# A change to a kernel

A Trainium2 kernel in raw Bass. Each change is traced through the code before it is run; then its result is given, and at the end why.

## The inputs

The reference program's inputs, by name, type and shape:

~~~text
x: float32 [4, 512, 256]
ctx_1024: float32 [4, 512, 256]
g_xattn: float32 [1]
g_ffn: float32 [1]
L0_xattn_Wq: float32 [256, 256]
L0_xattn_bq: float32 [256]
L0_xattn_Wk: float32 [256, 256]
L0_xattn_bk: float32 [256]
L0_xattn_Wv: float32 [256, 256]
L0_xattn_bv: float32 [256]
L0_xattn_Wo: float32 [256, 256]
L0_xattn_bo: float32 [256]
L0_ffn_w_router: float32 [256, 8]
L0_ffn_fc1_w: float32 [8, 256, 512]
L0_ffn_fc2_w: float32 [8, 256, 256]
L0_ffn_gate_w: float32 [256, 512]
L0_ffn_up_w: float32 [256, 512]
L0_ffn_down_w: float32 [512, 256]
~~~

## The kernel

This version passes the check below. Parts that the changes do not touch are left out, as marked.

~~~python
from contextlib import ExitStack
import concourse.bass as bass
from concourse import mybir
P = 128
ALU = mybir.AluOpType
ACT = mybir.ActivationFunctionType
AX = mybir.AxisListType
F32 = mybir.dt.float32
F32R = mybir.dt.float32r
U32 = mybir.dt.uint32
I32 = mybir.dt.int32
def flamingo_layer(nc, x, ctxT, g_xattn, g_ffn, WqT, bq, WkT, bk, WvT, bv, WoT, bo,
                   w_router, fc1_w, fc2_w, gate_w, up_w, down_w, out):
    B, S, D = x.shape
    H = 16
    DK = D // H
    T = B * S
    NT = T // P
    TB = S // P
    DC = D // P
# ... lines 21 to 25 left out
    G = 4
    NG = H // G
    GROUPS = B * NG
# ... lines 29 to 32 left out
    HALF = P // 2
    KS = TERMS * DK
    KM = KS + 2
    VW = 2 * DK
    VS = DK + 1
    VROW = (H - 1) * VS + VW
    UR = 32
# ... lines 40 to 44 left out
    UN = 3
    FIRST_MIXED = 2 * UN
# ... lines 47 to 52 left out
    TURNED = GROUPS - 2
    r_scr = nc.dram_tensor("o_scales", (TURNED, G, S), F32, kind="Internal").ap()
# ... lines 55 to 60 left out
    with ExitStack() as stack:
        def sb(name, shape, dt=F32):
            return stack.enter_context(nc.sbuf_tensor(name, shape, dt))
        def sem(name):
            return stack.enter_context(nc.semaphore(name))
        def sems(name, n):
            return [sem(f"{name}{i}") for i in range(n)]
        ident = sb("ident", [P, P])
        before = sb("before", [P, P])
        ones = sb("ones", [P, P])
        W = {n: sb(f"w_{n}", [P, DC, D]) for n in "qkvo"}
# ... lines 72 to 93 left out
        with nc.sbuf_tensor("QK", [P, 8192], F32R) as QK:
            pass
        R1 = sb("R1", [P, 8192])
        R2 = sb("R2", [P, 8192])
        R3 = sb("R3", [P, 8192])
        R4 = sb("R4", [P, NT * VROW + 1024])
        PS = stack.enter_context(nc.psum_tensor("PS", [P, 8, 512], F32))
        fc1 = R3[:, :].rearrange("p (c e n) -> p c e n", c=DC, e=E)
        XN = R2[:, 0:2048].rearrange("p (s t d) -> p s t d", s=2, t=TB)
        XNT = R2[:, 2048:4096].rearrange("p (s c n) -> p s c n", s=2, c=DC)
        CT = R2[:, 4096:6144].rearrange("p (s c n) -> p s c n", s=2, c=DC)
        QP = R3[:, 4096:8192].rearrange("p (j a n) -> p j a n", j=4, a=2)
        QS = [QK[:, 1024 * g:1024 * (g + 1)].rearrange("p (h n) -> p h n", h=2) for g in range(NG)]
# ... lines 107 to 112 stand in the diff
        mparts = sb("mparts", [2 * G * TB, 2, P])
        rden = sb("rden", [P, 2, TB, G])
        DENS = sb("DENS", [P, 2, G * TB])
        SCALE = sb("SCALE", [P, 2, G * TB])
        SCALES = W["v"][:, :, :].rearrange("p c d -> p (c d)")
        CTX = CH[:, :, :].rearrange("p t d -> p (t d)")[:, 24:24 + TURNED // 2 * S].rearrange("p (n s) -> p n s", s=S)
        LAST = W["k"][:, :, :].rearrange("p c d -> p (c d)").rearrange("p (q w) -> p q w", q=TB)
        CTT = R4[:, 0:512]
        H2T = R1[:, 0:4096].rearrange("p (c n) -> p c n", c=DC)
        SG = R2[:, 4096:5120].rearrange("p (s n) -> p s n", s=2)
        HS = R1[:, 4096:8192].rearrange("p (s c n) -> p s c n", s=2, c=IC)
        XG = R4[:, 3072:3072 + UN * DT].rearrange("p (s d) -> p s d", s=UN)
        XGT = R4[:, 768:1536].rearrange("p (s d) -> p s d", s=UN)
        HE = R4[:, 1536:2304].rearrange("p (s d) -> p s d", s=UN)
        HET = R4[:, 2304:3072].rearrange("p (s d) -> p s d", s=UN)
# ... lines 128 to 131 left out
        GA = R3[:, :].rearrange("p (t k d) -> p t k d", t=NT, k=2)
# ... lines 133 to 173 left out
        w_in = {n: sem(f"w_in_{n}") for n in ("q", "k", "v", "o", "router", "shared", "fc1", "fc2", "bias", "small")}
        x_in = sems("x_in", B)
        ct_in = sems("ct_in", 2)
        const_ready, consts, units_io = sem("const_ready"), sem("consts"), sem("units_io")
        fu1_dve, fu1_act, fu2_dve, fu2_act = (sem(n) for n in ("fu1_dve", "fu1_act", "fu2_dve", "fu2_act"))
        scaled = sem("scaled")
        ln_stats, ln_mv, ln_ve, ln_rstd = sem("ln_stats"), sem("ln_mv"), sem("ln_ve"), sem("ln_rstd")
        xn_ready, xt_done, xnt_ready = sem("xn_ready"), sem("xt_done"), sem("xnt_ready")
        qk_done, v_done = sem("qk_done"), sem("v_done")
        wq_scaled = sem("wq_scaled")
        high_ready, low_ready = sem("high_ready"), sem("low_ready")
        qp_out = sems("qp_out", 4)
        va_ready = sem("va_ready")
        bv_ready, bvo_done, bo_scaled = sem("bv_ready"), sem("bvo_done"), sem("bo_scaled")
        va_ones = sem("va_ones")
        ld_group = sems("ld_group", NG)
        kones = sem("kones")
# ... lines 191 to 197 stand in the diff
        ct_t, wo_done, x1_ready = (sem(n) for n in ("ct_t", "wo_done", "x1_ready"))
        ctt_ready, h2t_ready = sems("ctt_ready", DC), sems("h2t_ready", DC)
        wr_zero, lt_done, lt_ready = sem("wr_zero"), sem("lt_done"), sem("lt_ready")
        tg_bo_ready, x_biased = sem("tg_bo_ready"), sem("x_biased")
        h2_ready, h2_t, lg_done, lg_ready = (sem(n) for n in ("h2_ready", "h2_t", "lg_done", "lg_ready"))
        dve_route, chosen, ranked, placed = sem("dve_route"), sem("chosen"), sem("ranked"), sem("placed")
        counted, table_ready, gap_ready, exp_sc = sem("counted"), sem("table_ready"), sem("gap_ready"), sem("exp_sc")
        tokens_in, token_of, dest_ready, combined = (sem(n) for n in ("tokens_in", "token_of", "dest_ready", "combined"))
        zero_ready, zero_out, padded, scattered = sem("zero_ready"), sem("zero_out"), sem("padded"), sem("scattered")
        gu_done, silu_ready, hs_ready, down_done, base_ready = (sem(n) for n in ("gu_done", "silu_ready", "hs_ready", "down_done", "base_ready"))
        xg_in = sems("xg_in", UN)
        xg_t, xgt_ready, h1_done, se_ready, he_ready, he1 = (sem(n) for n in ("xg_t", "xgt_ready", "h1_done", "se_ready", "he_ready", "he1"))
        he_t, het_ready, y_done, y_ready = (sem(n) for n in ("he_t", "het_ready", "y_done", "y_ready"))
        y_out = sems("y_out", UN)
        ga_in = sems("ga_in", B)
        tile_ready, out_done = sem("tile_ready"), sem("out_done")
        block = stack.enter_context(nc.Block())
        def wait(eng, s, n):
            if not isinstance(n, int) or n > 0:
                eng.wait_ge(s, n)
        def mixed(j):
            return j in MIXED_AT
        def rows_in(j):
            return sum(16 * UP if mixed(i) else 16 for i in range(j % UN, j + 1, UN))
        def table_column(j):
# ... lines 223 to 228 stand in the diff
        def max_tile(n):
            i, m = divmod(n, G * TB)
            h, m = divmod(m, 2 * TB)
            qt, r = m // 2, m % 2
# ... lines 233 to 240 stand in the diff
        BE = B - 2
        COMBINED = ((0, 0, 0, 8), (2, 2, 2, 2))
        TAIL = TB * GROUPS - 6
        WARM = 16
        USERS = [("wo", 0, 0), ("wo", 0, 1), ("wo", 1, 0), ("wo", 1, 1), ("h2_t", 0, 0), ("h2_t", 0, 1), ("wo", 2, 0),
                 ("router", 0, 0), ("wo", 2, 1), ("h2_t", 1, 0), ("h2_t", 1, 1), ("rank", 0, 0), ("router", 1, 0),
                 ("ctx_t", 3, 1), ("rank", 1, 0), ("wo", 3, 0), ("wo", 3, 1), ("h2_t", 2, 0), ("h2_t", 2, 1),
                 ("router", 2, 0), ("rank", 2, 0), ("h2_t", 3, 0), ("h2_t", 3, 1), ("router", 3, 0), ("rank", 3, 0),
                 ("count", 0, 0)]
        def bank(kind, b, part=0):
            return 4 + USERS.index((kind, b, part)) % 3
        def gu_bank(n, k):
# ... lines 253 to 272 left out
        def ctt(b, c):
            n = DC * b + c
            return CTX[:, n, :] if n < TURNED // 2 else CTT
# ... lines 276 to 278 left out
        def _(sp):
# ... lines 280 to 301 left out
            def load_group(i, pieces=range(UNIT)):
                b, g = divmod(i, NG)
                if i >= NG:
                    for r in range(2):
                        sp.wait_ge(st_done[r], G // 2 * TB * (i - NG + 1))
# ... lines 307 to 309 left out
                for piece in pieces:
                    t, r = divmod(piece, 2)
                    at = slice(HALF * r + t * DK, HALF * r + (t + 1) * DK)
                    sp.dma_start(QS[g][at, :, :].bitcast(F32),
                                 q_scr[b, Q_PART[t], rows, :].rearrange("(h r d) n -> r d h n", r=2, d=DK)[r])\
                      .then_inc(ld_group[g], 16)
                    sp.dma_start(KST[g][at, :, :].bitcast(F32),
                                 k_scr[b, K_PART[t], rows, :].rearrange("(h r d) n -> r d h n", r=2, d=DK)[r])\
                      .then_inc(ld_group[g], 16)
            def load_max(i):
                sp.wait_ge(m_ready, TB * (i + 1))
                for part in range(2):
# ... lines 322 to 328 stand in the diff
                sp.dma_start(r_scr[i].rearrange("j (q n) -> (j q) n", n=G * TB), SCALE[:, i % 2, :]).then_inc(scale_out[i % 2], 16)
            def load_scale(i):
                sp.wait_ge(scale_out[i % 2], times(i))
                if i == 0:
                    sp.wait_ge(v_done, 2 * B)
                wait(sp, ctx_scaled, i // 2)
                sp.dma_start(SCALES[64 * (i % 2):64 * (i % 2 + 1), :],
                             r_scr[i].unsqueeze(1).to_broadcast([G, DK, S])).then_inc(scale_in[i % 2], 16)
            def load_expert(e):
                e = slice(e, e + 1)
                for c in range(DC):
                    sp.dma_start(fc1[:, c, e, :], fc1_w[e, c * P:(c + 1) * P, :].rearrange("e p n -> p e n"))\
# ... lines 341 to 344 left out
            EXPERTS_AT = {GROUPS - NG: (0,), GROUPS - 2: (1, 2)}
# ... lines 346 to 355 left out
            for i in range(GROUPS):
                if i and (i + 3) % NG == 0 and i + 3 < GROUPS:
                    parts_stored((i + 3) // NG)
                if 0 < i and i + 3 < GROUPS:
                    load_group(i + 3, range(0, UNIT - 2))
                if i + 1 < GROUPS:
                    load_max(i + 1)
                if 0 < i and i + 3 < GROUPS:
                    load_group(i + 3, range(UNIT - 2, UNIT))
                if 0 <= i - 1 < TURNED:
                    load_sums(i - 1)
                if 0 <= i - 2 < TURNED:
                    store_scale(i - 2)
                if 0 <= i - 3 < TURNED:
                    load_scale(i - 3)
                if i == GROUPS - NG + 1:
                    for t_, src in ((wgate, gate_w), (wup, up_w), (wdown, down_w)):
                        sp.dma_start(t_[:, :, :], src.rearrange("(c p) n -> p c n", p=P)).then_inc(w_in["shared"], 16)
                    sp.wait_ge(wr_zero, 1)
                    sp.dma_start(wr[:, :, 0:E], w_router.rearrange("(c p) n -> p c n", p=P)).then_inc(w_in["router"], 16)
                if i == 4:
                    parts_stored(B - 1)
                for e in EXPERTS_AT.get(i, ()):
                    load_expert(e)
                if i == GROUPS - 1:
                    sp.wait_ge(zero_ready, 3)
                    sp.dma_start(slot_x[E * CAP:ROWS, :].rearrange("(n p) d -> p n d", p=P),
# ... lines 383 to 388 stand in the diff
            unit_rows = [sp.alloc_register(f"unit_rows_{g}") for g in range(UP)]
            def rows_at(register, count, last):
                return bass.ds(sp.snap(register, min_val=0, max_val=last - count), count)
            sp.wait_ge(table_ready, 1)
            for e in range(E):
                sp.reg_load(pad_row[e], pad[0:1, e:e + 1])
                sp.dma_start(slot_x[rows_at(pad_row[e], UR, E * CAP), :], ZERO[0:UR, :]).then_inc(padded, 16)
            sp.wait_ge(table_ready, 3)
            for u in range(UN):
                sp.reg_load(load_row[u], row[0:1, u:u + 1])
            sp.wait_ge(zero_out, 16)
            sp.wait_ge(padded, 16 * E)
# ... lines 401 to 430 left out
            for n in range((NT - TB) // 2):
                b, h = divmod(n, 2)
# ... lines 433 to 440 left out
        def _(pool):
# ... lines 442 to 465 left out
            nc.gpsimd.memset(VA[:, :, :], 1.0).then_inc(va_ones, 1)
# ... lines 467 to 474 left out
            for g in range(NG):
                nc.gpsimd.memset(KST[g][:, :, :].bitcast(F32), 1.0).then_inc(kones, 1)
# ... lines 477 to 494 left out
            def scale_context(n):
                for h in range(2):
                    pool.wait_ge(ctx_in[h], 16 * G * (n + 1))
                    pool.wait_ge(scale_in[h], 16 * (n + 1))
                nc.gpsimd.tensor_tensor(CTX[:, n, :], CTX[:, n, :], SCALES, ALU.mult).then_inc(ctx_scaled, 1)
# ... lines 500 to 509 left out
            for g in range(UP):
                pool.wait_ge(units_io, 2 + g)
                nc.gpsimd.iota(unit_at[UR * g:UR * (g + 1), :], [[UP, MIXED]], base=g, channel_multiplier=0,
                               allow_small_or_imprecise_dtypes=True).then_inc(units_io, 1)
            pool.wait_ge(units_io, 2 + UP)
            nc.gpsimd.iota(unit_io[:, 0, :], [[1, UP * MIXED]], base=0, channel_multiplier=0,
                           allow_small_or_imprecise_dtypes=True).then_inc(units_io, 1)
            nc.gpsimd.iota(unit_io[:, 1, :], [[UR, UP * MIXED]], base=0, channel_multiplier=0,
                           allow_small_or_imprecise_dtypes=True).then_inc(units_io, 1)
            pool.wait_ge(units_io, 4 + UP)
            pool.wait_ge(xn_ready, NT)
            pool.wait_ge(tg_bo_ready, 1)
# ... lines 522 to 538 stand in the diff
            scatter(1, (0, 1))
            rstd_second(3)
            scatter(1, (2, 3))
            for b in range(2, B):
                scatter(b)
            for j in range(SLOTS):
                pool.wait_ge(dest_ready, j + 1)
                pool.wait_ge(y_ready, j + 1)
                nc.gpsimd.indirect_dma_start(token_y, bass.IndirectOffsetOnAxis(ap=dest[:, j:j + 1], axis=0),
                                             YE[:, j % UN, :], None).then_inc(y_out[j % UN], 16)
        @block.scalar
        def _(act):
# ... lines 551 to 554 left out
            def v_copy(b, h):
                act.wait_ge(v_done, 2 * b + h + 1)
                at = slice(b * TB + 2 * h, b * TB + 2 * h + 2)
                nc.scalar.copy(VA[:, at, 0:H * VS].rearrange("p t (h w) -> p t h w", w=VS)[:, :, :, 0:DK],
# ... lines 559 to 569 left out
            def xnt_copy(b):
                if b >= 2:
                    act.wait_ge(qk_done, 4 * (b - 1))
                for c in range(DC):
                    act.wait_ge(xt_done, 2 * b + c + 1)
                    nc.scalar.copy(XNT[:, b % 2, c, :], PS[:, c, :]).then_inc(xnt_ready, 1)
# ... lines 576 to 586 left out
            for b in range(B):
# ... lines 588 to 592 left out
                if b + 2 < B:
                    load_context(b + 2)
                if b == 0:
                    xnt_copy(0)
                    v_copy(1, 0)
                if 0 < b < B - 1:
                    xnt_copy(b + 1)
                first_part(b, 2)
                first_part(b, 3)
                if b == 0:
                    xnt_copy(1)
                if b == 0:
# ... lines 605 to 618 stand in the diff
            for i in range(GROUPS):
                for kt in range(TB):
                    for j in range(G):
# ... lines 622 to 634 stand in the diff
                if n >= 2:
                    act.wait_ge(hs_ready, n - 1)
                nc.scalar.activation(SG[:, n % 2, :], PS[:, gu_bank(n, 0), :], ACT.Silu).then_inc(silu_ready, 1)
            silu(0, 0)
            silu(0, 1)
            h2t_first(2)
            silu(0, 2)
            silu(0, 3)
            h2t_first(3)
            for b in range(1, BE):
                for c in range(IC):
                    silu(b, c)
                if b == 1:
                    act.wait_ge(gap_ready, 1)
                    nc.scalar.activation(sc[:, 1, :], sc[:, 0, :], ACT.Exp).then_inc(exp_sc, 1)
            act.wait_ge(xg_t, 1)
            nc.scalar.copy(XGT[:, 0, :], PS[:, 0, 0:D]).then_inc(xgt_ready, 1)
            def hidden_copy(j, u):
                act.wait_ge(he_t, j + 1)
                nc.scalar.copy(HET[:, u, :], PS[:, 4, 0:IE]).then_inc(het_ready, 1)
# ... lines 655 to 657 left out
            def unit_first(m, c):
# ... lines 659 to 663 left out
                for r, g in zip(fu_act, (2, 3)):
                    nc.scalar.copy(FU1[:, g, c:c + 1, :], fc1[:, c, unit_expert(r), :]).then_inc(fu1_act, 1)
            def unit_second(m):
                act.wait_ge(y_done, MIXED_AT[m] - UN + 1)
                for r, g in zip(fu_act, (2, 3)):
                    for c in range(IE // P):
                        nc.scalar.copy(FU2[:, g, c:c + 1, :], fc2[:, c, unit_expert(r), :]).then_inc(fu2_act, 1)
            for j in range(SLOTS):
# ... lines 672 to 675 left out
                if j + 1 < SLOTS:
                    act.wait_ge(xg_t, j + 2)
                    nc.scalar.copy(XGT[:, (u + 1) % UN, :], PS[:, 0, 0:D]).then_inc(xgt_ready, 1)
                if j:
                    hidden_copy(j - 1, (j - 1) % UN)
                m, at = divmod(j - (FIRST_MIXED - UN), UN)
                if 0 <= m < MIXED:
                    if at < DC:
                        unit_first(m, at)
# ... lines 685 to 691 left out
        def _(dve):
            def layernorm(b, n0):
# ... lines 694 to 700 left out
                nc.vector.tensor_scalar(var_eps[:, sl], mv[:, sl, 1], EPS, None, ALU.add).then_inc(ln_ve, 1)
# ... lines 702 to 707 left out
            def one_max(n):
                i, _, at = max_tile(n)
                dve.wait_ge(smax_done[n % 2], n // 2 + 1)
                nc.vector.tensor_reduce(nmax[:, i % 2, at:at + 1], PS[:, smax_bank(n), :], AX.X,
# ... lines 712 to 716 left out
            def two_max(n):
                i, _, at = max_tile(n)
                for r in range(2):
                    dve.wait_ge(smax_done[r], n // 2 + 1)
                nc.vector.tensor_reduce(nmax[:, i % 2, at:G * TB:G * TB // 2], PS[:, smax_bank(n):smax_bank(n) + 2, :], AX.X,
# ... lines 722 to 728 left out
            def turn_max(i):
# ... lines 730 to 732 left out
                for k in range(TB):
                    at = slice(32 * k, 32 * (k + 1))
                    nc.vector.transpose(mparts[:, i % 2, at], nmax_parts[at, i % 2, :, :].rearrange("p a n -> p (a n)"))\
                      .then_inc(m_ready, 1)
            def rest(b, j):
                dve.wait_ge(high_ready, 4 * b + j + 1)
                nc.vector.scalar_tensor_tensor(out=QP[:, j, 1, :], in0=PS[:, qk_bank(b, j), :],
                                               scalar=bias_sc[:, 1 - j // 2, j % 2:j % 2 + 1], in1=QP[:, j, 0, :],
                                               op0=ALU.add, op1=ALU.subtract).then_inc(low_ready, 1)
# ... lines 742 to 780 left out
            def denominators(i):
                dve.wait_ge(ot_t, i - TURNED + 1)
                if i >= TURNED + 2:
                    dve.wait_ge(ctx_ready, i - TURNED - 1)
                o = PS[:, 7, :].rearrange("p (q h w) -> p q h w", q=TB, h=G)
                nc.vector.reciprocal(rden[:, i % 2, :, :], o[:, :, :, DK]).then_inc(rden_ready, 1)
            def head_out(i):
                dve.wait_ge(rden_ready, i - TURNED + 1)
                o = PS[:, 7, :].rearrange("p (q h w) -> p q h w", q=TB, h=G)
                nc.vector.tensor_tensor(
                    LAST[:, :, (i - TURNED) * G * DK:(i - TURNED + 1) * G * DK].rearrange("p q (h w) -> p q h w", h=G),
                    o[:, :, :, 0:DK], rden[:, i % 2, :, :].unsqueeze(3).to_broadcast([P, TB, G, DK]),
                    ALU.mult).then_inc(ctx_ready, 1)
            def bias_row():
                dve.wait_ge(bo_scaled, 1)
                dve.wait_ge(bvo_done, 1)
                nc.vector.scalar_tensor_tensor(out=tg_bo[:, :], in0=PS[:, 3, 0:D], scalar=tg[:, 0:1], in1=tg_bo[:, :],
                                               op0=ALU.mult, op1=ALU.add).then_inc(tg_bo_ready, 1)
# ... lines 799 to 801 left out
            def residual(b, halves=(0, 1)):
                dve.wait_ge(x_biased, TB * (b + 1))
                for h in halves:
                    dve.wait_ge(wo_done, 2 * b + h + 1)
                    tt = slice(b * TB + 2 * h, b * TB + 2 * h + 2)
                    nc.vector.scalar_tensor_tensor(out=X[:, tt, :], in0=PS[:, bank("wo", b, h), :].rearrange("p (t d) -> p t d", t=2),
                                                   scalar=tg[:, 0:1], in1=X[:, tt, :], op0=ALU.mult, op1=ALU.add)\
# ... lines 809 to 812 left out
            def h2t_second(b):
                dve.wait_ge(h2_t, 2 * b + 2)
                for r in range(2):
                    dve.wait_ge(st_done[r], G // 2 * TB * (GROUPS - 1 + b // 2))
# ... lines 817 to 834 left out
            def shared_out(b, h):
                dve.wait_ge(down_done, 2 * b + h + 1)
                tt = slice(b * TB + 2 * h, b * TB + 2 * h + 2)
                nc.vector.scalar_tensor_tensor(out=X[:, tt, :], in0=PS[:, 6 + h, :].rearrange("p (t d) -> p t d", t=2),
                                               scalar=tg[:, 1:2], in1=X[:, tt, :], op0=ALU.mult, op1=ALU.add)\
                    .then_inc(base_ready, 1)
            def shared_tile(t):
                dve.wait_ge(down_done, 2 * (B - 1) + t + 1)
                nc.vector.scalar_tensor_tensor(out=X[:, NT - TB + t, :], in0=PS[:, down_bank(B - 1, t), 0:D],
                                               scalar=tg[:, 1:2], in1=X[:, NT - TB + t, :], op0=ALU.mult, op1=ALU.add)\
# ... lines 845 to 855 left out
            def choose(b):
# ... lines 857 to 865 left out
                step(nc.vector.tensor_tensor(OHS[:, sl, :], OH[:, sl, 0, :], OH[:, sl, 1, :], ALU.add))
                for t in tiles:
                    ins = nc.vector.tensor_tensor(PRE[:, t + 1, :], PRE[:, t, :], OHS[:, t, :], ALU.add)
# ... lines 869 to 873 left out
            def place(b):
                sl = slice(b * TB, (b + 1) * TB)
                dve.wait_ge(ranked, b + 1)
                step(nc.vector.tensor_tensor(RK[:, :, :], PS[:, bank("rank", b), 0:TB * E].rearrange("p (t e) -> p t e", t=TB),
                                             ecap[:, :].unsqueeze(1).to_broadcast([P, TB, E]), ALU.add))
                step(nc.vector.tensor_tensor(PM[:, sl, :, :], OH[:, sl, :, :],
                                             RK[:, :, :].unsqueeze(2).to_broadcast([P, TB, 2, E]), ALU.mult))
                step(nc.vector.tensor_reduce(posf[:, sl, :], PM[:, sl, :, :], AX.X, ALU.add))
                nc.vector.tensor_copy(pos[:, sl, :], posf[:, sl, :]).then_inc(placed, 1)
                dve.wait_ge(placed, b + 1)
            def tabulate():
# ... lines 885 to 888 left out
                nc.vector.tensor_tensor(pad[:, :], PS[0:1, bank("count", 0), 0:E], ecap[0:1, :], ALU.add).then_inc(table_ready, 1)
                step(nc.vector.tensor_reduce(tl[:, 0, :], cnt_gt[:, :, :], AX.X, ALU.add))
                many([nc.vector.scalar_tensor_tensor(out=rest_of[:, :], in0=tl[:, 0, :], scalar=-float(P), in1=total,
                                                     op0=ALU.mult, op1=ALU.add),
                      nc.vector.tensor_scalar(hop[:, 0, :], tl[0:1, 0, :], -float(P), float(CAP), ALU.mult, ALU.add)])
                summed(tl)
                step(nc.vector.tensor_tensor(ge[:, 0, 0:WHOLE, :], io40[:, :].unsqueeze(2).to_broadcast([P, WHOLE, E]),
                                             tl[:, 3, :].unsqueeze(1).to_broadcast([P, WHOLE, E]), ALU.is_ge))
                many([nc.vector.tensor_tensor(ge[0:1, 1, 0:WHOLE, :], ge[0:1, 0, 0:WHOLE, :],
                                              hop[:, 0, :].unsqueeze(1).to_broadcast([1, WHOLE, E]), ALU.mult),
                      nc.vector.tensor_reduce(eidf[:, 0:WHOLE], ge[:, 0, 0:WHOLE, :], AX.X, ALU.add)])
                step(nc.vector.tensor_reduce(rowf[:, 0:WHOLE], ge[0:1, 1, 0:WHOLE, :], AX.X, ALU.add))
                nc.vector.scalar_tensor_tensor(out=row[:, :], in0=io40[0:1, :], scalar=float(P), in1=rowf[:, 0:WHOLE],
                                               op0=ALU.mult, op1=ALU.add).then_inc(table_ready, 1)
                nc.vector.tensor_scalar(eid[:, :], eidf[0:1, 0:WHOLE], float(E - 1), None, ALU.min).then_inc(table_ready, 1)
            def summed(rows):
                for n, d in enumerate((1, 2, 4)):
                    many([nc.vector.tensor_copy(rows[:, n + 1, 0:d], rows[:, n, 0:d]),
                          nc.vector.tensor_tensor(rows[:, n + 1, d:E], rows[:, n, d:E], rows[:, n, 0:E - d], ALU.add)])
            def tabulate_units():
# ... lines 909 to 913 left out
                many([nc.vector.tensor_reduce(un[:, 1, :], rest_gt[:, :, :], AX.X, ALU.add),
                      nc.vector.tensor_copy(taken[:, 0:1], capped[:, 0:1]),
                      nc.vector.tensor_tensor(taken[:, 1:E], capped[:, 1:E], capped[:, 0:E - 1], ALU.subtract)])
                step(nc.vector.scalar_tensor_tensor(out=un[:, 2, :], in0=tl[:, 0, :], scalar=float(UP), in1=un[:, 1, :],
                                                    op0=ALU.mult, op1=ALU.add))
                step(nc.vector.scalar_tensor_tensor(out=un[:, 0, :], in0=taken[:, 0:E], scalar=-1.0 / UR, in1=un[:, 2, :],
                                                    op0=ALU.mult, op1=ALU.add))
                many([nc.vector.tensor_scalar(hop[:, 1, :], un[0:1, 0, :], -float(UR), float(CAP), ALU.mult, ALU.add),
                      nc.vector.tensor_tensor(hop[:, 2, :], taken[0:1, 1:E + 1], taken[0:1, 0:E], ALU.subtract)])
                step(nc.vector.tensor_tensor(hop[:, 0, :], hop[:, 1, :], hop[:, 2, :], ALU.add))
                summed(un)
# ... lines 925 to 928 left out
                many([nc.vector.tensor_reduce(eidf[:, WHOLE:SLOTS], gem[:, :, :], AX.X, ALU.add),
                      nc.vector.tensor_reduce(ueidf[:, :], ge[0:1, 0, :, :], AX.X, ALU.add),
                      nc.vector.tensor_tensor(ge[0:1, 1, :, :], ge[0:1, 0, :, :],
                                              hop[:, 0, :].unsqueeze(1).to_broadcast([1, UP * MIXED, E]), ALU.mult)])
                step(nc.vector.tensor_reduce(rowf[:, :], ge[0:1, 1, :, :], AX.X, ALU.add))
                nc.vector.scalar_tensor_tensor(out=unit_row[:, :], in0=rowf[:, :], scalar=taken[0:1, 0:1],
                                               in1=unit_io[:, 1, :], op0=ALU.add, op1=ALU.add).then_inc(table_ready, 1)
# ... lines 936 to 961 left out
            for i in range(GROUPS):
                for kt in range(TB):
                    t = smax_schedule(i, kt)
                    for h in range(2):
                        if t is not None:
                            two_max(TB * t + 2 * h)
                        if kt == 1 and h == 1 and i + 1 < GROUPS:
                            split_max(i + 1)
                        if kt == 2 and h == 0 and i + 1 < GROUPS:
                            turn_max(i + 1)
                        if kt == 1 and h == 0 and 0 <= i - 2 < TURNED:
                            scale_of(i - 2)
                        if kt == 1 and h == 0 and i > TURNED:
                            denominators(i - 1)
                        if kt == 1 and h == 1 and i > TURNED:
                            head_out(i - 1)
                    tail(TB * i + kt - TAIL)
            logits_turned(1)
            denominators(GROUPS - 1)
            head_out(GROUPS - 1)
# ... lines 982 to 1012 left out
            def scales():
                dve.wait_ge(exp_sc, 1)
                step(nc.vector.tensor_scalar(sc[:, 2, :], sc[:, 1, :], 1.0, None, ALU.add))
# ... lines 1016 to 1024 left out
            def destination(j):
                u = j % UN
                dve.wait_ge(xg_in[u], rows_in(j))
                nc.vector.scalar_tensor_tensor(out=destf[:, j:j + 1], in0=XG[:, u, D + 1:DT], scalar=eidf[:, table_column(j):table_column(j) + 1],
                                               in1=XG[:, u, D:D + 1], op0=ALU.not_equal, op1=ALU.add).then_inc(token_of, 1)
# ... lines 1030 to 1049 left out
            for j in range(SLOTS):
                it, u = divmod(j, UN)
# ... lines 1052 to 1062 left out
                m, at = divmod(j - (FIRST_MIXED - UN), UN)
                if 0 <= m < MIXED:
                    if at < DC:
                        unit_first(m, at)
# ... lines 1067 to 1070 left out
            def combine(t):
                dve.wait_ge(ga_in[t // TB], 16)
                dve.wait_ge(base_ready, 2 * min(t // TB + 1, B - 1))
                nc.vector.scalar_tensor_tensor(out=X[:, t, :], in0=GA[:, t, 0, :], scalar=scg[:, 0, t:t + 1],
                                               in1=X[:, t, :], op0=ALU.mult, op1=ALU.add).then_inc(combined, 1)
                dve.wait_ge(combined, t + 1)
                nc.vector.scalar_tensor_tensor(out=X[:, t, :], in0=GA[:, t, 1, :], scalar=scg[:, 1, t:t + 1],
                                               in1=X[:, t, :], op0=ALU.mult, op1=ALU.add).then_inc(tile_ready, 1)
# ... lines 1079 to 1093 left out
        def _(pe):
            mm = nc.tensor.matmul
            pe.wait_ge(consts, 1)
            for _ in range(WARM):
                mm(PS[:, 7, 0:P], ones[:, :], ones[:, :], start=True, stop=True)
            pe.wait_ge(consts, 3)
            def rows_transpose(b):
                for c in range(DC):
# ... lines 1102 to 1105 left out
                    for t in range(TB):
                        last = nc.tensor.transpose(PS[:, c, t * P:(t + 1) * P], XN[:, b % 2, t, c * P:(c + 1) * P], ident[:, :])
                    last.then_inc(xt_done, 1)
            def scores_for_max(n):
                i, (h, r, qt), _ = max_tile(n)
                b, g = divmod(i, NG)
                if n % (G * TB) == 0:
                    pe.wait_ge(ld_group[g], 16 * 2 * UNIT * (b + 1))
                at = slice(HALF * r, HALF * r + KS)
                if n == 0:
                    pe.wait_ge(va_ready, 4)
                if n == 1:
                    pe.wait_ge(va_ready, 5)
                if n == 7:
                    pe.wait_ge(xnt_ready, 2 * B)
                if n == 14:
                    pe.wait_ge(low_ready, 4 * (B - 1))
                if n == 15:
                    pe.wait_ge(va_ready, 7)
                wait(pe, max_ready, max_user(n))
# ... lines 1126 to 1133 stand in the diff
                    scores_for_max(next(early))
            def value_rows(b, h, tiles=(0, 1)):
                pe.wait_ge(w_in["v"], 16)
                pe.wait_ge(ct_in[b % 2], 16 * (b // 2 + 1))
                if (b, h) in ((1, 0), (2, 0), (3, 0)):
                    pe.wait_ge(va_ready, (2, 3, 5)[b - 1])
                if b >= 2 and h == 1:
                    pe.wait_ge(xnt_ready, 2 * b + 1)
                if b == B - 1 and h == 0:
                    pe.wait_ge(max_ready, 6)
                for t in (2 * h + n for n in tiles):
                    for c in range(DC):
                        last = mm(PS[:, v_bank(b, h), (t % 2) * D:(t % 2 + 1) * D], CT[:, b % 2, c, t * P:(t + 1) * P],
                                  W["v"][:, c, :], start=(c == 0), stop=(c == DC - 1))
                    if t % 2:
                        last.then_inc(v_done, 1)
                    early_scores(EARLY_V[b][t])
            def chunk(b, j):
# ... lines 1152 to 1164 left out
                for c in range(DC):
                    last = mm(PS[:, qk_bank(b, j), :], w[:, c, (j % 2) * P:(j % 2 + 1) * P], src[:, b % 2, c, :],
                              start=(c == 0), stop=(c == DC - 1))
                last.then_inc(qk_done, 1)
# ... lines 1169 to 1177 left out
            chunk(0, 3)
            rows_transpose(1)
            value_rows(1, 1)
            for b in range(1, B):
                if b > 1:
                    value_rows(b, 0)
                    value_rows(b, 1)
                chunk(b, 0)
                chunk(b, 1)
                if b + 1 < B:
                    rows_transpose(b + 1)
                chunk(b, 2)
# ... lines 1190 to 1207 stand in the diff
                    last = nc.tensor.transpose(PS[:, 7, qt * P:(qt + 1) * P], OT[i % 2][:, qt * P:(qt + 1) * P], ident[:, :])
                last.then_inc(ot_t, 1)
            def bank_free(kind, b, part=0):
                n = USERS.index((kind, b, part))
                if n < 3:
                    pe.wait_ge(max_ready, maxima(G * TB * GROUPS))
                    return
                kind, b, part = USERS[n - 3]
                if kind == "ctx_t":
                    pe.wait_ge(ctt_ready[part], 1)
                if kind == "wo":
                    pe.wait_ge(x1_ready, 2 * b + part + 1)
# ... lines 1220 to 1225 left out
            def last_transpose():
                pe.wait_ge(ctx_ready, GROUPS - TURNED)
                bank_free("ctx_t", B - 1, 1)
                for t in range(TB):
                    last = nc.tensor.transpose(PS[:, bank("ctx_t", B - 1, 1), t * P:(t + 1) * P], LAST[:, t, :], ident[:, :])
                last.then_inc(ct_t, 1)
            def out_projection(b, halves=(0, 1)):
                pe.wait_ge(w_in["o"], 16)
                pe.wait_ge(ctx_scaled, min(DC * (b + 1), TURNED // 2))
                if b == B - 1:
                    pe.wait_ge(ctt_ready[1], 1)
                for h in halves:
                    bank_free("wo", b, h)
                    for t in range(2):
                        for c in range(DC):
                            last = mm(PS[:, bank("wo", b, h), t * D:(t + 1) * D],
                                      ctt(b, c)[:, (2 * h + t) * P:(2 * h + t + 1) * P],
                                      W["o"][:, c, :], start=(c == 0), stop=(c == DC - 1))
                    last.then_inc(wo_done, 1)
            def h2_transpose(b):
                pe.wait_ge(h2_ready, TB * (b + 1))
                for c in range(DC):
                    bank_free("h2_t", b, c)
                    for t in range(TB):
                        last = nc.tensor.transpose(PS[:, bank("h2_t", b, c), t * P:(t + 1) * P],
                                                   CH[:, b * TB + t, c * P:(c + 1) * P], ident[:, :])
                    last.then_inc(h2_t, 1)
            def router(b):
# ... lines 1254 to 1257 left out
                for t in range(TB):
                    for c in range(DC):
                        last = mm(PS[32 * t:32 * (t + 1), bank("router", b), 0:P], wr[:, c, :],
                                  H2T[:, c, b * S + t * P:b * S + (t + 1) * P],
                                  start=(c == 0), stop=(c == DC - 1), tile_position=(0, 32 * t))
                last.then_inc(lt_done, 1)
# ... lines 1264 to 1266 left out
            def rank(b):
                sl = slice(b * TB, (b + 1) * TB)
                at = PS[:, bank("rank", b), 0:TB * E]
                pe.wait_ge(chosen, b + 1)
                bank_free("rank", b)
                mm(at, before[:, :], OHS[:, sl, :].rearrange("p t e -> p (t e)"), start=True, stop=False)
                mm(at, ones[:, :], PRE[:, sl, :].rearrange("p t e -> p (t e)"), start=False, stop=True).then_inc(ranked, 1)
            def bias_product():
# ... lines 1275 to 1277 left out
                for c in range(DC):
                    last = mm(PS[:, 3, 0:D], bv_wide[:, c, :], W["o"][:, c, :], start=(c == 0), stop=(c == DC - 1))
                last.then_inc(bvo_done, 1)
# ... lines 1281 to 1295 left out
                if n == 5:
                    rank(0)
                    router(1)
            bias_product()
            early_scores(2)
            pe.wait_ge(consts, 9)
            for i in range(GROUPS):
                b, g = divmod(i, NG)
                pe.wait_ge(m_in[i % 2], 32 * (i // 2 + 1))
                if i < NG:
                    pe.wait_ge(kones, g + 1)
                def scores(kt, j):
# ... lines 1308 to 1318 stand in the diff
                    mx = [lambda n=TB * s + qt: scores_for_max(n) for qt in range(TB)] if s is not None else \
                        [lambda: None] * TB
                    scores(kt, 0)
                    scores(kt, 1)
                    mx[0]()
                    mx[1]()
                    scores(kt, 2)
                    mx[2]()
                    mx[3]()
                    scores(kt, 3)
                    if kt:
                        values(i, kt - 1)
                    elif i:
                        values(i - 1, TB - 1)
                    if kt == 1 and i > TURNED:
                        out_transpose(i - 1)
                    tail(TB * i + kt - TAIL)
            values(GROUPS - 1, TB - 1)
            def gate_or_up(b, c, k):
                n = IC * b + c
                if k == 0:
                    if n == 0:
# ... lines 1341 to 1347 stand in the diff
                    if n >= 2:
                        pe.wait_ge(hs_ready, n - 1)
                w = (wgate, wup)[k]
                for d in range(DC):
                    last = mm(PS[:, gu_bank(n, k), :], w[:, d, c * P:(c + 1) * P], H2T[:, d, b * S:(b + 1) * S],
                              start=(d == 0), stop=(d == DC - 1))
                if k == 1:
                    last.then_inc(gu_done, 1)
            def gate_up(b, c):
                gate_or_up(b, c, 0)
                gate_or_up(b, c, 1)
            def down_part(b, c, t):
# ... lines 1360 to 1362 left out
                last = mm(PS[:, down_bank(b, t), half * D:(half + 1) * D], HS[:, b % 2, c, t * P:(t + 1) * P],
                          wdown[:, c, :], start=(c == 0 and half == 0), stop=(c == IC - 1), skip_group_check=True)
                if c == IC - 1 and (t % 2 or b == B - 1):
                    last.then_inc(down_done, 1)
            def down(b, open_parts=0):
                for c in range(IC):
                    pe.wait_ge(hs_ready, IC * b + c + 1)
                    if b == 0:
                        pe.wait_ge(ctx_ready, GROUPS - TURNED)
# ... lines 1372 to 1374 left out
            def count():
                pe.wait_ge(placed, B)
                bank_free("count", 0)
                mm(PS[:, bank("count", 0), 0:E], ones[:, :], PRE[:, NT, :], start=True, stop=True).then_inc(counted, 1)
            assert BE == 2 and IC == 4
            gate_or_up(0, 0, 0)
            out_transpose(GROUPS - 1)
# ... lines 1382 to 1419 left out
            def transpose_rows(j):
# ... lines 1421 to 1423 left out
                for c in range(DC):
                    last = nc.tensor.transpose(PS[:, 0, c * P:(c + 1) * P], XG[:, u, c * P:(c + 1) * P], ident[:, :])
                last.then_inc(xg_t, 1)
            def transpose_hidden(j):
# ... lines 1428 to 1430 left out
                for c in range(IE // P):
                    last = nc.tensor.transpose(PS[:, 4, c * P:(c + 1) * P], HE[:, u, c * P:(c + 1) * P], ident[:, :])
                last.then_inc(he_t, 1)
            def first_product(j):
# ... lines 1435 to 1437 left out
                if mixed(j):
# ... lines 1439 to 1441 left out
                    for c in range(DC):
                        for g in range(UP):
                            last = mm(PS[UR * g:UR * (g + 1), 1 + u, :], XGT[:, u, c * P + UR * g:c * P + UR * (g + 1)],
                                      FU1[:, g, c, :], start=(c == 0), stop=(c == DC - 1), tile_position=(0, UR * g))
                else:
                    e = expert_of(expert1[u])
                    for c in range(DC):
                        last = mm(PS[:, 1 + u, :], XGT[:, u, c * P:(c + 1) * P], fc1[:, c, e, :],
                                  start=(c == 0), stop=(c == DC - 1))
                last.then_inc(h1_done, 1)
            def second_product(j):
# ... lines 1453 to 1455 left out
                if mixed(j):
# ... lines 1457 to 1459 left out
                    for c in range(IE // P):
                        for g in range(UP):
                            last = mm(PS[UR * g:UR * (g + 1), 5 + u, 0:D], HET[:, u, c * P + UR * g:c * P + UR * (g + 1)],
                                      FU2[:, g, c, :], start=(c == 0), stop=(c == IE // P - 1), tile_position=(0, UR * g))
                else:
                    e = expert_of(expert2[u])
                    for c in range(IE // P):
                        last = mm(PS[:, 5 + u, 0:D], HET[:, u, c * P:(c + 1) * P], fc2[:, c, e, :],
                                  start=(c == 0), stop=(c == IE // P - 1))
                last.then_inc(y_done, 1)
# ... lines 1470 to 1507 left out
def kernel(**inputs):
# ... lines 1509 to 1512 left out
    B, S, D = a['x'].shape
# ... lines 1514 to 1532 left out
~~~

## The check

Each version is built for the chip and then run in the instruction-level simulator with its race detector on. The run must end, and the outputs must be finite and agree with the reference within bounds. A version can fail by a data race, a semaphore race, a deadlock, NaN or inf, wrong values, a read of memory that it has not written, or a refusal by the build. The simulator fills memory that was never written with NaN and refuses most reads of bytes that still belong to an earlier tile.

## Change 1, to the kernel above

~~~diff
--- before.py
+++ after.py
@@ -107,6 +107,7 @@
         KST = [QK[:, 4096 + 1024 * g:4096 + 1024 * (g + 1)].rearrange("p (h n) -> p h n", h=2) for g in range(NG)]
         PT = R2[:, :].rearrange("p (k h n) -> p k h n", k=TB, h=G)
         VA = R4[:, 0:NT * VROW].rearrange("p (t w) -> p t w", t=NT)
+        PART = [R3[:, 2560 + 512 * n:2560 + 512 * (n + 1)] for n in range(TB - 1)]
         OT = [R4[:, NT * VROW + 512 * i:NT * VROW + 512 * (i + 1)] for i in range(2)]
         nmax = sb("nmax", [P, 2, G * TB])
         nmax_parts = sb("nmax_parts", [P, 2, 2, G * TB])
@@ -191,7 +192,8 @@
         smax_done, max_ready = sems("smax_done", 2), sem("max_ready")
         high_max, split_ready, m_ready = sem("high_max"), sem("split_ready"), sem("m_ready")
         m_in = sems("m_in", 2)
-        st_done, exp_done, pv_done, ot_ready = sems("st_done", 2), sem("exp_done"), sem("pv_done"), sem("ot_ready")
+        summed = sem("summed")
+        st_done, exp_done, pv_done, sums_out = sems("st_done", 2), sem("exp_done"), sem("pv_done"), sem("sums_out")
         ot_t, rden_ready, ctx_ready = sem("ot_t"), sem("rden_ready"), sem("ctx_ready")
         ctx_in, den_in, scale_out = sems("ctx_in", 2), sems("den_in", 2), sems("scale_out", 2)
         scale_ready, scale_in, ctx_scaled = sem("scale_ready"), sems("scale_in", 2), sem("ctx_scaled")
@@ -223,6 +225,7 @@
             return WHOLE + MIXED_AT.index(j) if mixed(j) else WHOLE_AT.index(j)
         def units(m):
             return range(UP * m, UP * (m + 1))
+        STEPS = GROUPS * TB
         EARLY = 6 * G
         EARLY_V = ((0, 0, 0, 0), (0, 0, 0, 0), (0, 0, 0, 0), (1, 1, 2, 2))
         EARLY_J = ((0, 0, 0, 0), (0, 0, 0, 0), (2, 2, 2, 2), (2, 2, 2, 2))
@@ -233,8 +236,10 @@
             return i, (h, r, qt), 2 * TB * r + TB * h + qt
         def maxima(tiles):
             return min(tiles, EARLY) + max(tiles - EARLY, 0) // 2
-        def score_turn(i, kt, j):
-            return G * (TB * i + kt) + j
+        def score_turn(n, j):
+            return (G + 1) * n + j - (n > 0)
+        def values_turn(n):
+            return (G + 1) * (n + 1) + G - 1 if n + 1 < STEPS else (G + 1) * n + G - 1
         def smax_schedule(i, kt):
             s = 4 * i + EARLY // TB + kt
             return s if s < GROUPS * G else None
@@ -322,7 +327,7 @@
                     sp.dma_start(QS[i % NG][KS + part:P:HALF, :, :].bitcast(F32).rearrange("p h n -> p (h n)"),
                                  mparts[G * TB * part:G * TB * (part + 1), i % 2, :]).then_inc(m_in[i % 2], 16)
             def load_sums(i):
-                sp.wait_ge(ot_ready, i + 1)
+                sp.wait_ge(summed, (TB - 1) * (i + 1))
                 sp.dma_start(DENS[:, i % 2, :], OT[i % 2][DK:P:P // G, :].rearrange("j (q n) -> j q n", n=G * TB)).then_inc(den_in[i % 2], 16)
             def store_scale(i):
                 sp.wait_ge(scale_ready, i + 1)
@@ -383,6 +388,8 @@
                                  ZERO[:, :].unsqueeze(1).to_broadcast([P, SPARE, DT])).then_inc(zero_out, 16)
             load_scale(TURNED - 1)
             for e in range(3, E):
+                if e == 5:
+                    sp.wait_ge(summed, (TB - 1) * GROUPS)
                 load_expert(e)
             pad_row = [sp.alloc_register(f"pad_row_{e}") for e in range(E)]
             load_row = [sp.alloc_register(f"load_row_{u}") for u in range(UN)]
@@ -522,17 +529,31 @@
             for t in range(NT):
                 nc.gpsimd.tensor_tensor(X[:, t, :], X[:, t, :], tg_bo[:, :], ALU.add).then_inc(x_biased, 1)
             def pack_out(i):
-                pool.wait_ge(ot_ready, i + 1)
+                pool.wait_ge(summed, (TB - 1) * (i + 1))
                 for j in range(G):
                     at = G * DK * (i % 2) + DK * j
                     pool.dma_start(CTX[at:at + DK, i // 2, :], OT[i % 2][P // G * j:P // G * j + DK, :]).then_inc(ctx_in[i % 2], 16)
-            for i in range(1, GROUPS - 1):
-                pack_out(i - 1)
+            def add_part(i, kt):
+                pool.wait_ge(sums_out, TB * i + kt + 1)
+                pool.wait_ge(summed, (TB - 1) * i + kt - 1)
+                nc.gpsimd.tensor_tensor(OT[i % 2], OT[i % 2], PART[kt - 1], ALU.add).then_inc(summed, 1)
+            for i in range(TURNED):
+                add_part(i, 1)
+                add_part(i, 2)
                 if i >= 4 and i % 2 == 0:
                     scale_context((i - 4) // 2)
+                add_part(i, 3)
+                pack_out(i)
+            add_part(TURNED, 1)
             rstd_second(0)
+            add_part(TURNED, 2)
+            add_part(TURNED, 3)
+            scale_context(TURNED // 2 - 2)
             rstd_second(1)
+            add_part(TURNED + 1, 1)
             scale_context(TURNED // 2 - 1)
+            add_part(TURNED + 1, 2)
+            add_part(TURNED + 1, 3)
             scatter(0, (0,))
             rstd_second(2)
             scatter(0, (1, 2, 3))
@@ -605,14 +626,15 @@
                     v_copy(1, 1)
             act.wait_ge(w_in["small"], 64)
             nc.scalar.activation(tg[:, :], gates[:, :], ACT.Tanh).then_inc(scaled, 1)
-            def out_copy(i):
-                act.wait_ge(pv_done, TB * (i + 1))
-                if 2 <= i < TURNED + 2:
+            def sums_copy(n):
+                i, kt = divmod(n, TB)
+                act.wait_ge(pv_done, n + 1)
+                if kt == 0 and 2 <= i < TURNED + 2:
                     act.wait_ge(ctx_in[i % 2], G * times(i - 2))
                     act.wait_ge(den_in[i % 2], times(i - 2))
-                if i >= TURNED + 2:
-                    act.wait_ge(ot_t, i - TURNED - 1)
-                nc.scalar.copy(OT[i % 2], PS[:, 3, :]).then_inc(ot_ready, 1)
+                if kt and i:
+                    act.wait_ge(summed, (TB - 1) * (i - 1) + kt)
+                nc.scalar.copy(PART[kt - 1] if kt else OT[i % 2], PS[:, values_turn(n) % 4, :]).then_inc(sums_out, 1)
             def h2t_first(b):
                 act.wait_ge(h2_t, 2 * b + 1)
                 nc.scalar.copy(H2T[:, 0, b * S:(b + 1) * S], PS[:, bank("h2_t", b, 0), :]).then_inc(h2t_ready[0], 1)
@@ -622,13 +644,13 @@
                         act.wait_ge(st_done[j % 2], G // 2 * (TB * i + kt) + j // 2 + 1)
                         if i:
                             act.wait_ge(pv_done, TB * (i - 1) + kt + 1)
-                        nc.scalar.activation(PT[:, kt, j, :], PS[:, score_turn(i, kt, j) % 3, :], ACT.Exp).then_inc(exp_done, 1)
+                        nc.scalar.activation(PT[:, kt, j, :], PS[:, score_turn(TB * i + kt, j) % 4, :], ACT.Exp).then_inc(exp_done, 1)
                         n = TB * i + kt - TAIL
                         if j == 3 and n in (2, 4):
                             h2t_first(n // 2 - 1)
-                        if j == 0 and kt == 1 and i:
-                            out_copy(i - 1)
-            out_copy(GROUPS - 1)
+                    if TB * i + kt:
+                        sums_copy(TB * i + kt - 1)
+            sums_copy(STEPS - 1)
             def silu(b, c):
                 n = IC * b + c
                 act.wait_ge(gu_done, n + 1)
@@ -1126,8 +1148,17 @@
                 mm(PS[:, smax_bank(n), :], QS[g][at, h, qt * P:(qt + 1) * P], KST[g][at, h, :],
                    start=True, stop=True).then_inc(smax_done[n % 2], 1)
             def turn_free(turn):
-                if turn >= 3:
-                    pe.wait_ge(exp_done, turn - 2)
+                held = turn - 4
+                if held < 0:
+                    return
+                if held < G:
+                    pe.wait_ge(exp_done, held + 1)
+                    return
+                n, j = divmod(held + 1, G + 1)
+                if j < G and n < STEPS:
+                    pe.wait_ge(exp_done, G * n + j + 1)
+                else:
+                    pe.wait_ge(sums_out, n)
             early = iter(range(EARLY))
             def early_scores(count):
                 for _ in range(count):
@@ -1190,18 +1221,17 @@
                 chunk(b, 3)
             def values(i, kt):
                 b, g = divmod(i, NG)
-                pe.wait_ge(exp_done, G * (TB * i + kt + 1))
-                if kt == 0 and i:
-                    pe.wait_ge(ot_ready, i)
-                if kt == 0 and i == 0:
+                n = TB * i + kt
+                pe.wait_ge(exp_done, G * (n + 1))
+                turn_free(values_turn(n))
+                if n == 0:
                     pe.wait_ge(va_ready, 2 * B)
-                    pe.wait_ge(tg_bo_ready, 1)
                 for j in range(G):
-                    last = mm(PS[32 * j:32 * j + VW, 3, :], VA[:, b * TB + kt, (g * G + j) * VS:(g * G + j) * VS + VW], PT[:, kt, j, :],
-                              start=(kt == 0), stop=(kt == TB - 1), tile_position=(0, 32 * j))
+                    last = mm(PS[32 * j:32 * j + VW, values_turn(n) % 4, :], VA[:, b * TB + kt, (g * G + j) * VS:(g * G + j) * VS + VW], PT[:, kt, j, :],
+                              start=True, stop=True, tile_position=(0, 32 * j))
                 last.then_inc(pv_done, 1)
             def out_transpose(i):
-                pe.wait_ge(ot_ready, i + 1)
+                pe.wait_ge(summed, (TB - 1) * (i + 1))
                 pe.wait_ge(max_ready, maxima(G * TB * GROUPS))
                 wait(pe, ctx_ready, i - TURNED)
                 for qt in range(TB):
@@ -1308,11 +1338,13 @@
                     n = G * (TB * i + kt) + j
                     if n < 2:
                         pe.wait_ge(low_ready, 4 * B - 1 + n)
-                    turn = score_turn(i, kt, j)
+                    if n == 3:
+                        pe.wait_ge(tg_bo_ready, 1)
+                    turn = score_turn(TB * i + kt, j)
                     turn_free(turn)
                     h, r = divmod(j, 2)
                     at = slice(HALF * r, HALF * r + KM)
-                    mm(PS[:, turn % 3, :], KST[g][at, h, kt * P:(kt + 1) * P], QS[g][at, h, :],
+                    mm(PS[:, turn % 4, :], KST[g][at, h, kt * P:(kt + 1) * P], QS[g][at, h, :],
                        start=True, stop=True).then_inc(st_done[r], 1)
                 for kt in range(TB):
                     s = smax_schedule(i, kt)
@@ -1341,7 +1373,7 @@
                         pe.wait_ge(w_in["shared"], 48)
                         pe.wait_ge(exp_done, G * TB * GROUPS)
                     if n == 1:
-                        pe.wait_ge(ot_ready, GROUPS)
+                        pe.wait_ge(sums_out, STEPS)
                     if c == 0:
                         for d in range(DC):
                             pe.wait_ge(h2t_ready[d], b + 1)
~~~

### Trace

1. Hunks in order.
 - `PART`: three 512-column slices of R3, columns 2560 to 4096.
 - Semaphores: `ot_ready` goes; `summed` and `sums_out` arrive.
 - `STEPS`, `score_turn(n, j)`, `values_turn(n)`: scores and value products share PSUM banks 0 to 3.
 - `load_sums` waits on `summed`; SP waits for all of `summed` before expert 5.
 - Pool: `add_part`, with a new order of `pack_out`, `scale_context` and `rstd_second`.
 - ACT: `sums_copy` per step instead of `out_copy` per group; Exp reads bank `% 4`.
 - PE: `turn_free` rewritten; `values` is `start=True, stop=True`; `out_transpose` waits on `summed`; `tg_bo_ready` moves to score 3; gate n == 1 waits `sums_out`.

2. Sizes. The layout fits D=256, S=512, B=4: DC=2, TB=4, DK=16, NG=4, GROUPS=16, TURNED=14, STEPS=64. VW=32, so each head's value product fills one quadrant.

3. Turn numbers. Step 0 scores take 0..3, step 1 takes 4..7, `values_turn(0)`=8, step 2 takes 9..12, values 1 takes 13. At the end, step 63 takes 314..317, values 62 takes 318 and values 63 takes 319. PE issues in that order (`values(i, kt - 1)` after `scores(kt, 3)`). No turn is repeated or skipped.

4. Does `turn_free` wait for the right reader? Turn 7 holds 3: `exp_done` 4. Turn 8 holds 4: divmod(5,5)=(1,0), `exp_done` 5, the Exp of turn 4. Turn 12 holds 8: (1,4), `sums_out` 1, the copy of values 0. Turn 17 holds 13: (2,4), `sums_out` 2. Turn 319 holds 315: (63,1), `exp_done` 254, the Exp of step 63 j=1. Each wait names the ACT read that empties the bank.

5. Can that ring deadlock? ACT runs the Exps of step n, then `sums_copy(n-1)`. PE at values 0 needs `exp_done` 5 and issued all of step 1 before. At turn 12 it needs `sums_out` 1; ACT needs `pv_done` 1, already issued. Values 1 (turn 13) needs `exp_done` 9; ACT reaches it after `sums_copy(0)`. The cycle is broken at each trip.

6. Value sums. Accumulation moves from PSUM to Pool. Four products with `start=True` go to four different quadrants, so no clear touches another group's open sum; the Trainium skill's PSUM page makes the zero region bank times written quadrants. Pool reads only SBUF (`OT`, `PART`), legal, all F32, in place elementwise.

7. `OT` and `PART` reuse. `sums_copy` with kt=0 writes `OT[i%2]`, waiting `ctx_in` and `den_in` of group i-2 for 2 <= i < 16, so all groups. `ctx_in` follows `pack_out`, which follows `summed` 3(i-1) for group i-2. With kt>0, i=1, kt=1 waits `summed` 1, exactly the add that read `PART[0]` for group 0; i=15, kt=3 waits 45, the add (14,3). `add_part` waits `sums_out` TB*i+kt+1 and `summed` 3i+kt-1, which orders successive Pool adds. Clean.

8. `PART` against R3. `fc1[c,e]` starts at 4096c+512e, so 2560..4096 is c=0, experts 5, 6, 7. Experts 0 to 4 miss it; SP waits `summed` 48 before expert 5. QP starts at 4096. Other early owners of R3 would be in left-out lines; no printed line shows one.

9. Name question: DVE has `def summed(rows)`. Does it hide the semaphore? It is local to the vector function, and no printed DVE line waits on the semaphore; SP, Pool, ACT and PE see the outer name.

10. Bank 3 at the start. `bias_product` writes PS bank 3 and `bias_row` reads it, giving `tg_bo_ready`. Score n=3 is turn 3, bank 3, and waits for it. The old dependence of `values` is thus earlier. `values` for n=0 still waits `va_ready` 8.

11. Bank ownership at the end. Turns 316 and 317 leave scores in banks 0 and 1; 318 and 319 leave values in 2 and 3. Gate n=0 waits all of `exp_done`; n=1 waits `sums_out` 64. `gu_bank` is left out. The old wait at n=1 guarded bank 3; the split is safe if n=0 takes 0 and 1, and nothing printed contradicts that.

12. Mid-loop Pool block. At i=4, `scale_context(0)` after `add_part(4,2)` needs `load_scale(1)`, in SP iteration 4, after `load_max(5)` (DVE step kt=2), `load_sums(3)` (`summed` 12, done) and `store_scale(2)` (DVE kt=1). PE in group 4 needs only group 3's adds through ACT, so it proceeds. `load_scale(1)` needs `ctx_scaled` 0. For i=12: `scale_context(4)` needs `load_scale(9)`, waiting `ctx_scaled` 4, given by i=10. All seven contexts occur: 0..4, then 5, then 6.

13. Tail. TAIL=58. PE at step 61 runs `out_transpose(14)`, needing `summed` 45, behind `rstd_second(0)` on Pool. Does `rstd_second(0)` need PE or DVE work after that point? Its body is left out. ACT at step 60 runs `h2t_first(0)` before Exp of step 61, so even the passing version needs `h2_transpose(0)` by PE tail 2; DVE likewise stops at `denominators(14)` in step 61 behind `ot_t`, so its share is done by tail 2. `add_part(14,1)` needs `sums_out` 58, copied after step 58. `add_part(14,3)` needs `sums_out` 60, copied after step 60 and `h2t_first(0)`. No cycle appears.

14. `rstd_second(1)` precedes `add_part(15,1)`; ACT's remaining copies need at most `summed` 45, so they do not depend on that add. `scale_context(6)` needs `load_scale(13)`, issued by SP before the expert 5 wait; `store_scale(13)` needs `scale_of(13)`, which DVE runs before `denominators(14)`. SP also passes `zero_ready` 3 first; its producer is left out. Then adds (15,2), (15,3) free `out_transpose(15)` and expert 5.

15. Silu writes SG in R2 over PT; `sums_copy(63)` ahead of it on ACT waits `pv_done` 64.

16. Weighing. The riskiest new access is ACT's write of `PART` beside Pool's read and the expert load, closed by `act.wait_ge(summed, (TB - 1) * (i - 1) + kt)` and the `e == 5` wait. The remaining exposure is the left-out tail and R3 owners. A pass is expected.

Verdict before the run: it passes the check (chance of passing: 82 in 100).

### Result

The version failed with a data race.

~~~text
PsumBankConflict: PSUM bank conflict (core 0): PE WRITE(PS) and the earlier Activation READ(PS) both use PSUM bank 2, partitions 0-31, and nothing orders them: the earlier instruction is Activation instruction #364 and engine PE is only synchronized with Activation instructions through #363.
Prior Instruction I-2872 : ACT TensorCopy wait:S[summed]>=44 out=[dt.float32@R3_set+3072:[[8192, 128], [1, 512]]] in=[dt.float32@PS_set+1024:[[4096, 128], [1, 512]]]  update:S[sums_out]++1
Current Instruction I-7985 :  PE Matmult wait:S[exp_done]>=253 out=[dt.float32@PS_set+1024:[[4096, 32], [1, 512]]] in=[dt.float32@R2_set+6144:[[8192, 128], [1, 512]], dt.float32@R4_set+4509:[[5616, 128], [1, 32]]] start_tensor_calc=True stop_tensor_calc=True tile_size=(128, 32) tile_position=(0, 0) 
~~~

## Trying a fix

The message says that PE writes bank 2, partitions 0-31, while ACT instruction #364 may still read it. ACT's input is `PS_set+1024`, bank 2; its output `R3_set+3072` is `PART[1]`, and `summed` 44 = 3*14+2 makes it `sums_copy(62)`. PE reads `R2_set+6144`, `PT` at kt=3, j=0, with `exp_done` 253: `values` for step 63. `values_turn(62)` is 5*63+3 = 318. The else branch, `(G + 1) * n + G - 1`, gives 5*63+3 = 318 for step 63 too, so both products take bank 2. `turn_free(318)` holds turn 314, a score, and asks only `exp_done` 253; PE does not wait for `sums_out` 63 before this product. Step 63 scores end at turn 317, so the last product needs turn 319. The numbering itself must supply it: an added wait would only serialise the doubled turn. Writer and reader both call `values_turn`.

~~~diff
--- before.py
+++ after.py
@@ -240,5 +240,5 @@
             return (G + 1) * n + j - (n > 0)
         def values_turn(n):
-            return (G + 1) * (n + 1) + G - 1 if n + 1 < STEPS else (G + 1) * n + G - 1
+            return (G + 1) * (n + 1) + G - 1 if n + 1 < STEPS else (G + 1) * n + G
         def smax_schedule(i, kt):
             s = 4 * i + EARLY // TB + kt
~~~

Step 63 now takes turn 319, bank 3. `turn_free` holds turn 315 there and asks `exp_done` 254, the Exp that last read bank 3, while `sums_copy(62)` keeps bank 2. Gate n == 1 still waits for `sums_out` 64, which covers both banks if n == 0 likely uses only 0 and 1. The remaining risk is the left-out `gu_bank` and the tail behind `out_transpose(15)`, which the first run had not reached; its printed waits form no cycle. Chance of passing: 86 in 100.

The patched version passed the check.

The run confirms that distinct last turns clear the message and that the tail completes; it does not test the other hunks singly, and the patched version was not run on a chip. The patch cures the fault and gives up nothing. "The numbering itself must supply it" is false: a PE wait for `sums_out` 63 before the last product would also order it. That `gu_bank` uses banks 0 and 1 was a guess at left-out lines.

## Why change 1 failed

The rule that decides is the code's own: a turn owns its bank until its reader is done, and `turn_free` looks four turns back, so it protects a bank only if no turn is used twice. ACT runs all Exps of step 63 before `sums_copy(62)`, so no count of `exp_done` covers that copy.

Before the change a group's four value products accumulated in bank 3 and were copied once, after the last, and the next group waited for `ot_ready`.

A chip could be harmed: the Trainium skill's PSUM page says that a TensorE write against a ScalarE read in one bank and quadrant raises an error and spoils the read, and step 62's sums could be lost outright.

The trace in hindsight. Step 3 went wrong. It states "values 62 takes 318 and values 63 takes 319" and then "No turn is repeated or skipped." For the last value the else branch gives 318. Putting 62 and 63 into the two branches would have shown the collision at once.

Step 4 built on it: no product has turn 319 in the failing version, so its "`exp_done` 254" check tested nothing. Its closing claim, "Each wait names the ACT read that empties the bank", is false for the last value product. Step 11 repeats the slip: "318 and 319 leave values in 2 and 3" is false there, since both products go to bank 2; it is true of the patched version. Step 16 therefore named the wrong riskiest access.

Step 7, on the reuse of `OT` and `PART`, holds.

To carry over. When a ring of PSUM banks is numbered by a formula with a special last branch, evaluate that branch and its neighbours and check that no two uses of the ring get the same number, unless a wait of its own orders them, since the wait that frees a slot assumes each turn is used once.
